# A change to a kernel

A Trainium2 kernel in Tile for eight cores. Each change is traced through the code before it is run; then its result is given, and at the end why.

## The inputs

From the reference program:

~~~python
kernel_name = 'mk_prb_d1_jaxref_r8_6bbae1'
~~~

The reference program's inputs, by name, type and shape, before any split over the cores:

~~~text
L0_attn_x: bfloat16 [32, 256, 128]
L0_attn_Wq: bfloat16 [128, 128]
L0_attn_Wk: bfloat16 [128, 128]
L0_attn_Wv: bfloat16 [128, 128]
L0_attn_Wo: bfloat16 [128, 128]
L0_ffn_ln1_w: bfloat16 [128]
L0_ffn_ln1_b: bfloat16 [128]
L0_ffn_in_proj_w: bfloat16 [384, 128]
L0_ffn_in_proj_b: bfloat16 [384]
L0_ffn_out_proj_w: bfloat16 [128, 128]
L0_ffn_out_proj_b: bfloat16 [128]
L0_ffn_ln2_w: bfloat16 [128]
L0_ffn_ln2_b: bfloat16 [128]
L0_ffn_router_w: bfloat16 [8, 128]
L0_ffn_w1: bfloat16 [8, 128, 256]
L0_ffn_w2: bfloat16 [8, 256, 128]
~~~

## The kernel

This version passes the check below.

~~~python
import ml_dtypes
import numpy as np
import concourse.bass as bass
import concourse.tile as tile
from concourse import mybir
BF = mybir.dt.bfloat16
F32 = mybir.dt.float32
I32 = mybir.dt.int32
ALU = mybir.AluOpType
ACTF = mybir.ActivationFunctionType
AX = mybir.AxisListType
EPS = 1e-5
SH_A = 40.0
SH_B = 32.0
NEG = -30000.0
LIM = 1e32
def input_shard_spec():
    return {}
def _const_table():
    row = np.arange(128)
    ident = np.eye(128, dtype=np.float32)
    pc = ident - 1.0 / 128
    t = row % 32
    s = np.arange(512) % 32
    maskb = np.where(s[None, :] >= t[:, None], 0.0, NEG).astype(np.float32)
    own = (row[:, None] // 32 == np.arange(4)[None, :]).astype(np.float32)
    feat = own * (row[:, None] % 32 < 10)
    m4 = ((row[:, None] % 32) // 8 == np.arange(4)[None, :]).astype(np.float32)
    return np.concatenate([ident, pc, feat, own, m4, maskb], axis=1).astype(ml_dtypes.bfloat16)
def kernel(tc: tile.TileContext, ins: dict, outs: list) -> None:
    nc = tc.nc
    out = outs[0]
    x = ins["L0_attn_x"]
    cbf_d = nc.inline_tensor(_const_table(), name="cbf")
    a_loc = nc.dram_tensor("a_loc", [4, 256, 128], BF, kind="Internal")
    a_all = nc.dram_tensor("a_all", [8, 4, 32, 128], BF, kind="Internal")
    with (
        tc.sbuf_pool(name="cst", bufs=1) as cp,
        tc.sbuf_pool(name="wk", bufs=2) as wp,
        tc.psum_pool(name="ps", bufs=2) as pp,
    ):
        def psm(shape, dt, name):
            return pp.tile(shape, dt, name=name, tag="m", bufs=3)
        def pss(shape, dt, name):
            return pp.tile(shape, dt, name=name, tag="s", bufs=2)
        def psa(shape, dt, name):
            return pp.tile(shape, dt, name=name, tag="a", bufs=1)
        cbf = cp.tile([128, 780], BF, name="cbft")
        wraw = cp.tile([128, 384], BF, name="wraw")
        xa = cp.tile([128, 4, 2, 128], BF, name="xa")
        xb = cp.tile([128, 8, 128], BF, name="xb")
        nc.scalar.dma_start(out=cbf[:, 0:268], in_=cbf_d[:, 0:268])
        pid_s = nc.sync.partition_id()
        nc.gpsimd.dma_start(out=wraw[:, 256:384], in_=ins["L0_attn_Wv"][:, :])
        nc.scalar.dma_start(out=wraw[:, 0:128], in_=ins["L0_attn_Wq"][:, :])
        nc.scalar.dma_start(out=wraw[:, 128:256], in_=ins["L0_attn_Wk"][:, :])
        nc.sync.dma_start(
            out=xa[:, 0, :, :], in_=x[bass.ds(pid_s * 4, 1), :, :].rearrange("o (p c) f -> p (o c) f", c=2))
        nc.sync.dma_start(
            out=xa[:, 1:4, :, :], in_=x[bass.ds(pid_s * 4 + 1, 3), :, :].rearrange("o (p c) f -> p o c f", c=2))
        for j in range(4):
            nc.sync.dma_start(out=xb[32 * j:32 * j + 32, :, :], in_=x[:, bass.ds(pid_s * 32 + j * 8, 8), :])
        ident = cbf[:, 0:128]
        pcen = cbf[:, 128:256]
        selm = cbf[:, 256:264]
        m4 = cbf[:, 264:268]
        maskb = cbf[:, 268:780]
        ipw = cp.tile([128, 3, 128], BF, name="ipw")
        opw = cp.tile([128, 128], BF, name="opw")
        wo = cp.tile([128, 128], BF, name="wo")
        w1 = cp.tile([128, 8, 256], BF, name="w1")
        w2 = cp.tile([128, 16, 128], BF, name="w2")
        vrow = cp.tile([7, 128], BF, name="vrow")
        orow = cp.tile([1, 128], BF, name="orow")
        rw = cp.tile([8, 128], BF, name="rw")
        nc.sync.dma_start(out=ipw[:], in_=ins["L0_ffn_in_proj_w"][:, :].rearrange("(c o) h -> o c h", o=128))
        for i, n in enumerate(("ln1_w", "ln1_b", "ln2_w", "ln2_b")):
            nc.sync.dma_start(out=vrow[i:i + 1, :], in_=ins["L0_ffn_" + n][:].unsqueeze(0))
        nc.sync.dma_start(out=vrow[4:7, :], in_=ins["L0_ffn_in_proj_b"][:].rearrange("(c o) -> c o", o=128))
        nc.sync.dma_start(out=opw[:], in_=ins["L0_ffn_out_proj_w"][:, :])
        nc.sync.dma_start(out=orow[:], in_=ins["L0_ffn_out_proj_b"][:].unsqueeze(0))
        nc.sync.dma_start(out=rw[:], in_=ins["L0_ffn_router_w"][:, :])
        nc.sync.dma_start(out=cbf[:, 268:780], in_=cbf_d[:, 268:780])
        nc.sync.dma_start(out=wo[:], in_=ins["L0_attn_Wo"][:, :])
        for q in range(2):
            nc.sync.dma_start(out=w1[:, 4 * q:4 * q + 4, :], in_=ins["L0_ffn_w1"][4 * q:4 * q + 4, :, :].rearrange("e h f -> h e f"))
        for q in range(2):
            nc.sync.dma_start(
                out=w2[:, 8 * q:8 * q + 8, :],
                in_=ins["L0_ffn_w2"][4 * q:4 * q + 4, :, :].rearrange("e (k f) h -> f (e k) h", f=128),
            )
        tok = cp.tile([128, 4, 2, 48, 32], BF, name="tok")
        onesb = cp.tile([128, 128], BF, name="onesb")
        onesf = cp.tile([128, 1], F32, name="onesf")
        nc.vector.memzero(tok[:, 0, 0, 0:32, :])
        nc.vector.memzero(tok[:, 0, 1, 0:32, :])
        nc.vector.memset(onesb[:], 1.0)
        nc.vector.memset(onesf[:], 1.0)
        vb = cp.tile([128, 8, 16, 9], BF, name="vb")
        for b in range(4):
            if b:
                nc.gpsimd.memzero(tok[:, b, 0, 0:32, :])
                nc.gpsimd.memzero(tok[:, b, 1, 0:32, :])
            for c in range(2):
                nc.gpsimd.memset(tok[:, b, c, 16:32, 10:12], 1.0)
                nc.gpsimd.memset(tok[:, b, c, 32:48, 8:9], 1.0)
        nc.gpsimd.memset(vb[:, :, :, 8:9], 1.0)
        def rsqrt(dst, v, n, name):
            t = cp.tile([128, n], F32, name=name + "t")
            y = cp.tile([128, n], F32, name=name + "y")
            nc.vector.tensor_scalar(out=t[:].bitcast(I32), in0=v.bitcast(I32), scalar1=1, scalar2=None, op0=ALU.arith_shift_right)
            nc.vector.tensor_scalar(out=y[:].bitcast(I32), in0=t[:].bitcast(I32), scalar1=-1, scalar2=0x5F3759DF, op0=ALU.mult, op1=ALU.add)
            for it in range(3):
                nc.vector.scalar_tensor_tensor(out=t[:], in0=y[:], scalar=-0.5, in1=y[:], op0=ALU.mult, op1=ALU.mult)
                nc.vector.tensor_tensor(out=t[:], in0=t[:], in1=v, op=ALU.mult)
                nc.vector.scalar_tensor_tensor(out=dst if it == 2 else y[:], in0=t[:], scalar=1.5, in1=y[:], op0=ALU.add, op1=ALU.mult)
        sta = cp.tile([128, 8, 6], F32, name="sta")
        mva = cp.tile([128, 8, 2], F32, name="mva")
        va = cp.tile([128, 24], F32, name="va")
        ra = cp.tile([128, 24], F32, name="ra")
        def a_stats(i):
            nc.vector.bn_stats(out=sta[:, i, :], in_=xa[:, i // 2, i % 2, :])
            nc.vector.bn_aggr(out=mva[:, i, :], in_=sta[:, i, :])
        a_stats(0)
        a_stats(1)
        nc.vector.tensor_scalar(out=va[:, 0:2], in0=mva[:, 0:2, 1], scalar1=EPS, scalar2=None, op0=ALU.add)
        rsqrt(ra[:, 0:2], va[:, 0:2], 2, "r0")
        wps = psm([128, 384], F32, "wps")
        nc.tensor.matmul(wps[:], lhsT=pcen, rhs=wraw[:], start=True, stop=True)
        wsum = cp.tile([128, 32], F32, name="wsum")
        wv32 = wps[:, 0:256].rearrange("p (h d) -> p h d", d=8)
        nc.vector.tensor_reduce(out=wsum[:], in_=wv32, axis=AX.X, op=ALU.add)
        wcc = cp.tile([128, 32, 8], F32, name="wcc")
        nc.vector.scalar_tensor_tensor(out=wcc[:], in0=wsum[:].unsqueeze(2).to_broadcast([128, 32, 8]), scalar=-0.125,
                                       in1=wv32, op0=ALU.mult, op1=ALU.add)
        whi = cp.tile([128, 384], BF, name="whi")
        wlo = cp.tile([128, 256], BF, name="wlo")
        wccf = wcc[:].rearrange("p h d -> p (h d)")
        nc.vector.tensor_copy(out=whi[:, 0:256], in_=wccf)
        nc.scalar.copy(out=whi[:, 256:384], in_=wps[:, 256:384])
        nc.vector.tensor_tensor(out=wlo[:], in0=wccf, in1=whi[:, 0:256], op=ALU.subtract)
        xta = cp.tile([128, 8, 128], BF, name="xta")
        def a_xt(lo, n):
            tp = psm([128, n, 128], BF, "tpa")
            for i in range(n):
                nc.tensor.transpose(tp[:, i, :], xa[:, (lo + i) // 2, (lo + i) % 2, :], ident)
            nc.scalar.copy(out=xta[:, lo:lo + n, :], in_=tp[:])
        a_xt(0, 2)
        a_xt(2, 4)
        a_xt(6, 2)
        stb = cp.tile([128, 8, 6], F32, name="stb")
        mvb = cp.tile([128, 8, 2], F32, name="mvb")
        xln = cp.tile([128, 8, 128], BF, name="xln")
        xnb = cp.tile([128, 8, 128], F32, name="xnb")
        nmr = cp.tile([128, 8], F32, name="nmr")
        def b_stats(i):
            nc.vector.bn_stats(out=stb[:, i, :], in_=xb[:, i, :])
            nc.vector.bn_aggr(out=mvb[:, i, :], in_=stb[:, i, :])
        def norms():
            vv = mvb[:, :, 1]
            nc.vector.tensor_scalar(out=va[:, 2:8], in0=mva[:, 2:8, 1], scalar1=EPS, scalar2=None, op0=ALU.add)
            nc.vector.tensor_scalar(out=va[:, 8:16], in0=vv, scalar1=EPS, scalar2=None, op0=ALU.add)
            nc.vector.tensor_scalar(out=va[:, 16:24], in0=vv, scalar1=1.0 + EPS, scalar2=EPS * EPS, op0=ALU.mult, op1=ALU.add)
            rsqrt(ra[:, 2:24], va[:, 2:24], 22, "r1")
            nc.vector.scalar_tensor_tensor(out=nmr[:], in0=mvb[:, :, 0], scalar=-1.0, in1=ra[:, 16:24], op0=ALU.mult, op1=ALU.mult)
            for i in range(8):
                if i % 2:
                    nc.scalar.activation(out=xln[:, i, :], in_=xb[:, i, :], func=ACTF.Identity, scale=ra[:, 16 + i:17 + i], bias=nmr[:, i:i + 1])
                else:
                    nc.vector.tensor_scalar(out=xln[:, i, :], in0=xb[:, i, :], scalar1=mvb[:, i, 0:1], scalar2=ra[:, 16 + i:17 + i],
                                            op0=ALU.subtract, op1=ALU.mult)
        def b_xnb(obias):
            for i in range(8):
                nc.gpsimd.tensor_scalar(out=xnb[:, i, :], in0=xb[:, i, :], scalar1=mvb[:, i, 0:1], scalar2=ra[:, 8 + i:9 + i],
                                        op0=ALU.subtract, op1=ALU.mult)
            nc.gpsimd.tensor_tensor(out=xnb[:], in0=xnb[:], in1=obias[:].unsqueeze(1).to_broadcast([128, 8, 128]), op=ALU.add)
        c7 = 1.0 / 7
        sq7 = cp.tile([128, 4, 2, 32], F32, name="sq7")
        def a_qkv(b):
            sq = wp.tile([128, 2, 256], F32, name="sq")
            for c in range(2):
                i = 2 * b + c
                qp = psm([128, 384], F32, "qp")
                nc.tensor.matmul(qp[:], lhsT=xta[:, i, :], rhs=whi[:], start=True, stop=False)
                nc.tensor.matmul(qp[:, 0:256], lhsT=xta[:, i, :], rhs=wlo[:], start=False, stop=True)
                nc.scalar.activation(out=sq[:, c, :], in_=qp[:, 0:256], func=ACTF.Square, scale=ra[:, i:i + 1])
                nc.vector.tensor_scalar(
                    out=tok[:, b, c, :, 0:8], in0=qp[:].rearrange("p (h d) -> p h d", d=8),
                    scalar1=ra[:, i:i + 1], scalar2=None, op0=ALU.mult,
                )
            s7 = sq7[:, b, :, :]
            nc.vector.tensor_reduce(out=s7.rearrange("p c h -> p (c h)"), in_=sq[:].rearrange("p c (h d) -> p (c h) d", d=8), axis=AX.X, op=ALU.add)
            nc.vector.tensor_scalar(out=tok[:, b, :, 16:32, 8], in0=s7[:, :, 16:32], scalar1=c7, scalar2=None, op0=ALU.mult)
            return s7
        mus = cp.tile([128, 4, 4], F32, name="mus")
        def a_mu1(b, s7, eng):
            kvs = psm([128, 16], F32, "kvs")
            for c in range(2):
                nc.tensor.matmul(kvs[:], lhsT=onesb[:], rhs=tok[:, b, c, 16:32, 8], start=(c == 0), stop=(c == 1))
            rk = wp.tile([128, 16], F32, name="rk")
            nc.vector.tensor_scalar(out=rk[:], in0=kvs[:], scalar1=1e-30, scalar2=None, op0=ALU.max)
            nc.vector.reciprocal(out=rk[:], in_=rk[:])
            u = wp.tile([128, 2, 16], F32, name="u")
            w = wp.tile([128, 2, 16], BF, name="w")
            nc.vector.scalar_tensor_tensor(out=u[:], in0=s7[:, :, 16:32], scalar=256.0 / 28.0,
                                           in1=rk[:].unsqueeze(1).to_broadcast([128, 2, 16]), op0=ALU.mult, op1=ALU.mult)
            eng.tensor_scalar(out=u[:], in0=u[:], scalar1=10.0, scalar2=0.1, op0=ALU.min, op1=ALU.max)
            for p in range(5):
                eng.tensor_tensor(out=w[:] if p == 4 else u[:], in0=u[:], in1=u[:], op=ALU.mult)
            nc.vector.tensor_scalar(
                out=tok[:, b, :, 0:16, 8:10], in0=s7[:, :, 0:16].unsqueeze(3).to_broadcast([128, 2, 16, 2]),
                scalar1=c7, scalar2=None, op0=ALU.mult)
            nc.vector.scalar_tensor_tensor(
                out=tok[:, b, :, 16:32, 9], in0=s7[:, :, 16:32], scalar=c7, in1=tok[:, b, :, 16:32, 8],
                op0=ALU.mult, op1=ALU.subtract)
            return w
        def a_mu2(b, w):
            mup = psm([128, 32], F32, "mup")
            for g in range(4):
                for c in range(2):
                    nc.tensor.matmul(
                        mup[:, g * 4:g * 4 + 4],
                        lhsT=tok[:, b, c, 16 + 4 * g:20 + 4 * g, :].rearrange("p h d -> p (h d)"),
                        rhs=w[:, c, 4 * g:4 * g + 4], start=(c == 0), stop=(c == 1))
            for c in range(2):
                nc.tensor.matmul(mup[:, 16:32], lhsT=onesb[:], rhs=w[:, c, :], start=(c == 0), stop=(c == 1))
            mum = wp.tile([128, 2, 4, 4], F32, name="mum")
            nc.vector.tensor_tensor(
                out=mum[:], in0=mup[:].rearrange("p (a g h) -> p a g h", a=2, g=4),
                in1=selm.rearrange("p (a h) -> p a h", a=2).unsqueeze(2).to_broadcast([128, 2, 4, 4]), op=ALU.mult)
            mur = wp.tile([128, 2, 4], F32, name="mur")
            nc.vector.tensor_reduce(out=mur[:], in_=mum[:], axis=AX.X, op=ALU.add)
            nc.vector.reciprocal(out=mur[:, 1, :], in_=mur[:, 1, :])
            mub = wp.tile([128, 4], BF, name="mub")
            nc.vector.tensor_tensor(out=mub[:], in0=mur[:, 0, :], in1=mur[:, 1, :], op=ALU.mult)
            nc.vector.tensor_copy(out=mus[:, b, :], in_=mub[:])
        def a_kt(src, mu, fast=False):
            kt = wp.tile([128, 4, 256], BF, name="kt")
            ktp = psm([128, 4, 256], BF, "ktp")
            for g in range(4):
                for c in range(2):
                    nc.tensor.transpose(ktp[:, g, c * 128:(c + 1) * 128],
                                        src[:, c, 16 + 4 * g:20 + 4 * g, :].rearrange("p h d -> p (h d)"), ident)
            for g in range(4):
                nc.vector.tensor_scalar(out=kt[:, g, :], in0=ktp[:, g, :], scalar1=mu[:, g:g + 1],
                                        scalar2=None, op0=ALU.subtract)
            return kt
        def a_qt(src, eng=None):
            qt = wp.tile([128, 4, 256], BF, name="qt")
            qtp = psm([128, 4, 256], BF, "qtp")
            for g in range(4):
                for c in range(2):
                    nc.tensor.transpose(qtp[:, g, c * 128:(c + 1) * 128],
                                        src[:, c, 4 * g:4 * g + 4, :].rearrange("p h d -> p (h d)"), ident)
            if eng is nc.scalar:
                nc.scalar.copy(out=qt[:], in_=qtp[:])
            else:
                nc.vector.tensor_copy(out=qt[:], in_=qtp[:])
            return qt
        def a_sc(qt, kt, g, hp):
            sp = pss([128, 2, 512], F32, "sp")
            for c in range(2):
                for hh in range(2):
                    r0 = 32 * (2 * hp + hh)
                    nc.tensor.matmul(
                        sp[:, hh, c * 256:(c + 1) * 256],
                        lhsT=kt[r0:r0 + 12, g, c * 128:(c + 1) * 128],
                        rhs=qt[r0:r0 + 12, g, :], start=True, stop=True)
            return sp
        def a_ex(sp, shift):
            pt = wp.tile([128, 2, 512], BF, name="pt", bufs=4)
            nc.scalar.activation(out=pt[:], in_=sp[:], func=ACTF.Exp, scale=0.125, bias=-shift)
            return pt
        def a_av(av, pt, src, g, hp):
            for hh in range(2):
                h = 4 * g + 2 * hp + hh
                for cs in range(2):
                    for c in range(2):
                        nc.tensor.matmul(
                            av[:, cs, h, :],
                            lhsT=pt[:, hh, c * 256 + cs * 128:c * 256 + cs * 128 + 128],
                            rhs=src[:, c, 32 + h, 0:9], start=(c == 0), stop=(c == 1))
        chka = cp.tile([128, 4, 2, 16], F32, name="chka")
        chkb = cp.tile([128, 4, 4, 8], F32, name="chkb")
        def a_norm(av, rc):
            nc.vector.reciprocal(out=rc, in_=av[:, :, :, 8])
            ao = wp.tile([128, 2, 16, 8], BF, name="ao")
            nc.vector.tensor_tensor(out=ao[:], in0=av[:, :, :, 0:8], in1=rc.unsqueeze(3).to_broadcast([128, 2, 16, 8]), op=ALU.mult)
            return ao
        def a_out(ao, dst):
            aop = psm([128, 2, 128], BF, "aop")
            for c in range(2):
                nc.tensor.transpose(aop[:, c, :], ao[:, c, :, :].rearrange("p h d -> p (h d)"), ident)
            aot = wp.tile([128, 2, 128], BF, name="aot")
            nc.vector.tensor_copy(out=aot[:], in_=aop[:])
            yp = psm([128, 2, 128], F32, "yp")
            for c in range(2):
                nc.tensor.matmul(yp[:, c, :], lhsT=aot[:, c, :], rhs=wo[:], start=True, stop=True)
            ya = wp.tile([128, 2, 128], BF, name="ya")
            nc.vector.tensor_copy(out=ya[:], in_=yp[:])
            nc.sync.dma_start(out=dst, in_=ya[:])
        def unsafe_flag(rc, name):
            cm = cp.tile([128, 128], F32, name=name + "cm")
            nc.vector.reciprocal(out=cm[:], in_=rc)
            nc.vector.tensor_tensor(out=cm[:], in0=cm[:], in1=rc, op=ALU.add)
            cs = cp.tile([128, 1], F32, name=name + "cs")
            nc.vector.tensor_reduce(out=cs[:], in_=cm[:], axis=AX.X, op=ALU.add)
            cps = psm([1, 1], F32, name + "cps")
            nc.tensor.matmul(cps[:], lhsT=cs[:], rhs=onesf[:], start=True, stop=True)
            fl = cp.tile([1, 1], I32, name=name + "fl")
            nc.vector.tensor_scalar(out=fl[:], in0=cps[:], scalar1=LIM, scalar2=0.0, op0=ALU.is_le, op1=ALU.is_equal)
            return nc.values_load(fl[0:1, 0:1], min_val=0, max_val=1)
        def a_exact():
            with tc.For_i(0, 4, 1) as bi:
                src = wp.tile([128, 2, 48, 32], BF, name="srcx", bufs=1)
                nc.vector.tensor_copy(out=src[:], in_=tok[:, bass.ds(bi, 1), :, :, :].rearrange("p o c h d -> p (o c) h d"))
                mux = wp.tile([128, 4], F32, name="mux", bufs=1)
                nc.vector.tensor_copy(out=mux[:], in_=mus[:, bass.ds(bi, 1), :].rearrange("p o g -> p (o g)"))
                kt = a_kt(src, mux)
                qt = a_qt(src)
                nm = wp.tile([128, 2, 16], F32, name="nm", bufs=1)
                for g in range(4):
                    for hp in range(2):
                        sp = pss([128, 2, 2, 256], F32, "spx")
                        for cs in range(2):
                            for hh in range(2):
                                r0 = 32 * (2 * hp + hh)
                                nc.tensor.matmul(sp[:, hh, cs, :], lhsT=qt[r0:r0 + 12, g, cs * 128:(cs + 1) * 128],
                                                 rhs=kt[r0:r0 + 12, g, :], start=True, stop=True)
                        h0 = 4 * g + 2 * hp
                        nc.vector.tensor_reduce(out=nm[:, :, h0:h0 + 2].rearrange("p c h -> p h c"), in_=sp[:], axis=AX.X, op=ALU.max)
                nmt = wp.tile([128, 2, 16, 32], BF, name="nmt", bufs=1)
                nc.vector.memzero(nmt[:])
                nc.vector.tensor_scalar(out=nmt[:, :, :, 10], in0=nm[:], scalar1=-1.0, scalar2=None, op0=ALU.mult)
                nc.vector.scalar_tensor_tensor(out=nmt[:, :, :, 11], in0=nm[:], scalar=-1.0, in1=nmt[:, :, :, 10],
                                               op0=ALU.mult, op1=ALU.subtract)
                nmp = psm([128, 4, 256], BF, "nmp")
                for g in range(4):
                    for c in range(2):
                        nc.tensor.transpose(nmp[:, g, c * 128:(c + 1) * 128],
                                            nmt[:, c, 4 * g:4 * g + 4, :].rearrange("p h d -> p (h d)"), ident)
                qt2 = wp.tile([128, 4, 256], BF, name="qt2", bufs=1)
                nc.vector.tensor_tensor(out=qt2[:], in0=nmp[:], in1=qt[:], op=ALU.add)
                av = psa([128, 2, 16, 9], F32, "avx")
                for g in range(4):
                    for hp in range(2):
                        a_av(av, a_ex(a_sc(qt2, kt, g, hp), 0.0), src, g, hp)
                rcx = wp.tile([128, 2, 16], F32, name="rcx", bufs=1)
                a_out(a_norm(av, rcx[:]), a_loc[bass.ds(bi, 1), :, :].rearrange("o (p c) f -> p (o c) f", c=2))
        def b_weights():
            tpw = psm([128, 6, 128], BF, "tpw")
            for i in range(3):
                nc.tensor.transpose(tpw[:, i, :], ipw[:, i, :], ident)
            nc.tensor.transpose(tpw[:, 3, :], opw[:], ident)
            nc.tensor.transpose(tpw[:, 4, 0:8], rw[:], ident[0:8, 0:8])
            nc.tensor.transpose(tpw[:, 5, 0:7], vrow[:], ident[0:7, 0:7])
            wts = cp.tile([128, 4, 128], BF, name="wts")
            nc.vector.tensor_copy(out=wts[:], in_=tpw[:, 0:4, :])
            rwt = cp.tile([128, 8], BF, name="rwt")
            nc.vector.tensor_copy(out=rwt[:], in_=tpw[:, 4, 0:8])
            vecf = cp.tile([128, 8], F32, name="vecf")
            nc.vector.tensor_copy(out=vecf[:, 0:7], in_=tpw[:, 5, 0:7])
            bvrep = cp.tile([128, 128], BF, name="bvrep")
            nc.gpsimd.tensor_copy(out=bvrep[:], in_=vecf[:, 6:7].to_broadcast([128, 128]))
            m4f = cp.tile([128, 4], F32, name="m4f")
            nc.gpsimd.tensor_copy(out=m4f[:], in_=m4)
            obp = psm([128, 128], F32, "obp")
            nc.tensor.matmul(obp[:], lhsT=bvrep[:], rhs=wts[:, 3, :], start=True, stop=False)
            nc.tensor.matmul(obp[:], lhsT=onesb[0:1, :], rhs=orow[:], start=False, stop=True)
            obias = cp.tile([128, 128], F32, name="obias")
            nc.vector.tensor_copy(out=obias[:], in_=obp[:])
            return wts, rwt, vecf, obias, m4f
        xlt = cp.tile([128, 8, 128], BF, name="xlt")
        qtb = cp.tile([128, 1024], BF, name="qtb")
        q4 = cp.tile([128, 4, 1024], BF, name="q4")
        ktb0 = cp.tile([128, 1024], BF, name="ktb0")
        ktb = cp.tile([128, 1024], BF, name="ktb")
        xltf = xlt[:].rearrange("p g t -> p (g t)")
        def b_xt(q, vecf):
            tp = psm([128, 4, 128], BF, "tpb")
            for i in range(4):
                nc.tensor.transpose(tp[:, i, :], xln[:, 4 * q + i, :], ident)
            nc.vector.tensor_scalar(out=xlt[:, 4 * q:4 * q + 4, :], in0=tp[:], scalar1=vecf[:, 0:1], scalar2=vecf[:, 1:2],
                                    op0=ALU.mult, op1=ALU.add)
        def b_qk(q, wts, vecf, m4f):
            sl = slice(512 * q, 512 * q + 512)
            p1 = psm([128, 512], F32, "pq")
            nc.tensor.matmul(p1[:], lhsT=wts[:, 0, :], rhs=xltf[:, sl], start=True, stop=True)
            nc.vector.tensor_scalar(out=qtb[:, sl], in0=p1[:], scalar1=vecf[:, 4:5], scalar2=None, op0=ALU.add)
            for j in range(4):
                nc.vector.tensor_scalar(out=q4[:, j, sl], in0=qtb[:, sl], scalar1=m4f[:, j:j + 1], scalar2=None, op0=ALU.mult)
            p2 = psm([128, 512], F32, "pk")
            nc.tensor.matmul(p2[:], lhsT=wts[:, 1, :], rhs=xltf[:, sl], start=True, stop=True)
            nc.vector.tensor_copy(out=ktb0[:, sl], in_=p2[:])
            k3 = ktb0[:, sl].rearrange("p (n s) -> p n s", s=32)
            nc.gpsimd.tensor_tensor(out=ktb[:, sl].rearrange("p (n s) -> p n s", s=32), in0=k3,
                                    in1=k3[:, :, 0:1].to_broadcast([128, 16, 32]), op=ALU.subtract)
        def b_v(q, wts):
            p3 = psm([128, 4, 16, 8], F32, "pv")
            for i in range(4):
                nc.tensor.matmul(p3[:, i, :, :].rearrange("p h d -> p (h d)"), lhsT=xlt[:, 4 * q + i, :], rhs=wts[:, 2, :], start=True, stop=True)
            nc.vector.tensor_copy(out=vb[:, 4 * q:4 * q + 4, :, 0:8], in_=p3[:])
        oln = cp.tile([128, 8, 128], BF, name="oln")
        def b_sc(kq, qq, rp):
            sb_ = pss([128, 2, 4, 128], F32, "sb")
            for r in range(2):
                nc.tensor.matmul(sb_[:, r, :, :].rearrange("p g c -> p (g c)"), lhsT=ident, rhs=maskb, start=True, stop=False,
                                 skip_group_check=True)
            for g in range(4):
                for r in range(2):
                    r0 = 32 * (2 * rp + r)
                    for j in range(4):
                        n0 = (g * 4 + j) * 32
                        nc.tensor.matmul(
                            sb_[32 * j:32 * j + 32, r, g, :].rearrange("p (h s) -> p h s", h=4),
                            lhsT=kq[r0:r0 + 32, n0:n0 + 32], rhs=qq[r0:r0 + 32, :, n0:n0 + 32],
                            start=False, stop=True, tile_position=(r0, 32 * j), skip_group_check=True)
            return sb_
        def b_av(pb, vq, dst, rc, rp):
            ob = psm([128, 4, 8, 9], F32, "ob")
            for g in range(4):
                for h in range(8):
                    for j in range(4):
                        nc.tensor.matmul(ob[32 * j:32 * j + 32, g, h, :], lhsT=pb[32 * j:32 * j + 32, h // 4, g, h % 4, :],
                                         rhs=vq[32 * j:32 * j + 32, g, 8 * rp + h, :], start=True, stop=True,
                                         tile_position=(32 * j, 32 * j))
            nc.vector.reciprocal(out=rc, in_=ob[:, :, :, 8])
            nc.vector.tensor_tensor(out=dst, in0=ob[:, :, :, 0:8], in1=rc.unsqueeze(3).to_broadcast([128, 4, 8, 8]), op=ALU.mult)
        isq8 = float(1.0 / np.sqrt(8.0))
        def b_ex(sb_):
            pb = wp.tile([128, 2, 4, 4, 32], BF, name="pb")
            nc.scalar.activation(out=pb[:].rearrange("p r g h s -> p (r g h s)"),
                                 in_=sb_[:].rearrange("p r g c -> p (r g c)"), func=ACTF.Exp, scale=isq8, bias=-SH_B)
            return pb
        oln4 = oln[:].rearrange("p g (r h d) -> p g r h d", r=2, d=8)
        def b_exact():
            with tc.For_i(0, 2, 1) as gi:
                kq = wp.tile([128, 512], BF, name="kqx", bufs=1)
                qq = wp.tile([128, 4, 512], BF, name="qqx", bufs=1)
                vq = wp.tile([128, 4, 16, 9], BF, name="vqx", bufs=1)
                nc.vector.tensor_copy(out=kq[:], in_=ktb[:, bass.ds(gi * 512, 512)])
                nc.vector.tensor_copy(out=qq[:], in_=q4[:, :, bass.ds(gi * 512, 512)])
                nc.vector.tensor_copy(out=vq[:], in_=vb[:, bass.ds(gi * 4, 4), :, :])
                for rp in range(2):
                    sb_ = b_sc(kq[:], qq[:], rp)
                    pb = wp.tile([128, 2, 4, 4, 32], BF, name="pb")
                    for r in range(2):
                        s1 = wp.tile([128, 512], F32, name="s1", bufs=1)
                        nc.vector.tensor_copy(out=s1[:], in_=sb_[:, r, :, :].rearrange("p g c -> p (g c)"))
                        s2 = wp.tile([128, 16, 32], F32, name="s2", bufs=1)
                        nc.vector.transpose(out=s2[:].rearrange("p h s -> p (h s)"), in_=s1[:])
                        m1 = wp.tile([128, 16], F32, name="m1", bufs=1)
                        nc.vector.tensor_reduce(out=m1[:], in_=s2[:], axis=AX.X, op=ALU.max)
                        nc.vector.tensor_tensor(out=s2[:], in0=s2[:], in1=m1[:].unsqueeze(2).to_broadcast([128, 16, 32]), op=ALU.subtract)
                        p1 = wp.tile([128, 512], BF, name="p1", bufs=1)
                        nc.scalar.activation(out=p1[:], in_=s2[:].rearrange("p h s -> p (h s)"), func=ACTF.Exp, scale=isq8)
                        nc.vector.transpose(out=pb[:, r, :, :, :].rearrange("p g h s -> p (g h s)"), in_=p1[:])
                    rcx = wp.tile([128, 4, 8], F32, name="rcy", bufs=1)
                    b_av(pb, vq[:], oln4[:, bass.ds(gi * 4, 4), rp, :, :], rcx[:], rp)
        x1 = cp.tile([128, 8, 128], F32, name="x1")
        h2t = cp.tile([128, 8, 128], BF, name="h2t")
        ge = cp.tile([128, 8, 8], F32, name="ge")
        stx = cp.tile([128, 8, 6], F32, name="stx")
        mvx = cp.tile([128, 8, 2], F32, name="mvx")
        olt = cp.tile([128, 8, 128], BF, name="olt")
        h2 = cp.tile([128, 8, 128], BF, name="h2")
        vx = cp.tile([128, 8], F32, name="vx")
        rx = cp.tile([128, 8], F32, name="rx")
        lg = cp.tile([128, 8, 8], F32, name="lg")
        def m_proj(q, wts):
            tp = psm([128, 4, 128], BF, "tpo")
            for i in range(4):
                nc.tensor.transpose(tp[:, i, :], oln[:, 4 * q + i, :], ident)
            nc.vector.tensor_copy(out=olt[:, 4 * q:4 * q + 4, :], in_=tp[:])
            p = psm([128, 4, 128], F32, "po")
            for i in range(4):
                nc.tensor.matmul(p[:, i, :], lhsT=olt[:, 4 * q + i, :], rhs=wts[:, 3, :], start=True, stop=True)
            nc.vector.tensor_tensor(out=x1[:, 4 * q:4 * q + 4, :], in0=p[:], in1=xnb[:, 4 * q:4 * q + 4, :], op=ALU.add)
        def m_norm(q):
            s = slice(4 * q, 4 * q + 4)
            for i in range(4 * q, 4 * q + 4):
                nc.vector.bn_stats(out=stx[:, i, :], in_=x1[:, i, :])
                nc.vector.bn_aggr(out=mvx[:, i, :], in_=stx[:, i, :])
            nc.vector.tensor_scalar(out=vx[:, s], in0=mvx[:, s, 1], scalar1=EPS, scalar2=None, op0=ALU.add)
            rsqrt(rx[:, s], vx[:, s], 4, f"rx{q}")
            for i in range(4 * q, 4 * q + 4):
                nc.vector.tensor_scalar(out=h2[:, i, :], in0=x1[:, i, :], scalar1=mvx[:, i, 0:1], scalar2=rx[:, i:i + 1],
                                        op0=ALU.subtract, op1=ALU.mult)
        def m_t(q, vecf):
            tp = psm([128, 4, 128], BF, "tph")
            for i in range(4):
                nc.tensor.transpose(tp[:, i, :], h2[:, 4 * q + i, :], ident)
            nc.vector.tensor_scalar(out=h2t[:, 4 * q:4 * q + 4, :], in0=tp[:], scalar1=vecf[:, 2:3], scalar2=vecf[:, 3:4],
                                    op0=ALU.mult, op1=ALU.add)
        def bc8(a):
            return a.unsqueeze(2).to_broadcast([128, 8, 8])
        ls = cp.tile([128, 8, 8], F32, name="ls")
        def m_router1(rwt):
            lp = psm([128, 8, 8], F32, "lp")
            for i in range(8):
                nc.tensor.matmul(lp[:, i, :], lhsT=h2t[:, i, :], rhs=rwt[:], start=True, stop=True)
            nc.vector.tensor_copy(out=lg[:], in_=lp[:])
            lm = cp.tile([128, 8], F32, name="lm")
            nc.vector.tensor_reduce(out=lm[:], in_=lg[:], axis=AX.X, op=ALU.max)
            nc.vector.tensor_tensor(out=ls[:], in0=lg[:], in1=bc8(lm[:]), op=ALU.subtract)
            nc.scalar.activation(out=ge[:], in_=ls[:], func=ACTF.Exp)
        def m_router2():
            eq = cp.tile([128, 8, 8], F32, name="eq")
            nc.vector.tensor_scalar(out=eq[:], in0=ls[:], scalar1=0.0, scalar2=None, op0=ALU.is_ge)
            l2 = cp.tile([128, 8, 8], F32, name="l2")
            nc.vector.scalar_tensor_tensor(out=l2[:], in0=eq[:], scalar=-1e30, in1=ls[:], op0=ALU.mult, op1=ALU.add)
            t2 = cp.tile([128, 8], F32, name="t2")
            nc.vector.tensor_reduce(out=t2[:], in_=l2[:], axis=AX.X, op=ALU.max)
            nc.vector.tensor_tensor(out=eq[:], in0=ls[:], in1=bc8(t2[:]), op=ALU.is_ge)
            gs = cp.tile([128, 8], F32, name="gs")
            nc.vector.tensor_reduce(out=gs[:], in_=ge[:], axis=AX.X, op=ALU.add)
            nc.vector.reciprocal(out=gs[:], in_=gs[:])
            nc.vector.tensor_tensor(out=ge[:], in0=ge[:], in1=eq[:], op=ALU.mult)
            nc.vector.tensor_tensor(out=ge[:], in0=ge[:], in1=bc8(gs[:]), op=ALU.mult)
        qks = {}
        ws = {}
        s7s = {}
        W = {}
        def prep_q(b):
            s7s[b] = a_qkv(b)
        def prep_1(b, eng):
            ws[b] = a_mu1(b, s7s[b], eng)
        def prep_2(b):
            a_mu2(b, ws[b])
        def prep_k(b):
            qks[b] = [None, a_kt(tok[:, b], mus[:, b, :])]
        def prep_t(b, eng=None):
            qks[b][0] = a_qt(tok[:, b], eng)
        prep_q(0)
        for i in range(2, 8):
            a_stats(i)
        prep_1(0, nc.vector)
        prep_2(0)
        prep_k(0)
        prep_t(0, nc.scalar)
        for i in range(8):
            b_stats(i)
        norms()
        def f_w():
            W["wts"], W["rwt"], W["vecf"], W["obias"], W["m4f"] = b_weights()
        def f_ifb():
            flag = unsafe_flag(chkb[:].rearrange("p u g h -> p (u g h)"), "fb")
            with tc.If(flag != 0):
                b_exact()
        fill = {
            0: [f_w, lambda: prep_q(1)],
            1: [lambda: prep_1(1, nc.vector), lambda: b_xnb(W["obias"])],
            2: [lambda: prep_2(1), lambda: b_xt(0, W["vecf"])],
            3: [lambda: prep_k(1), lambda: b_xt(1, W["vecf"])],
            4: [lambda: prep_t(1), lambda: b_qk(0, W["wts"], W["vecf"], W["m4f"])],
            5: [lambda: b_qk(1, W["wts"], W["vecf"], W["m4f"])],
            6: [lambda: b_v(0, W["wts"])],
            7: [lambda: b_v(1, W["wts"])],
            13: [lambda: prep_q(2)],
            14: [lambda: prep_1(2, nc.vector)],
            15: [lambda: prep_2(2)],
            16: [lambda: prep_k(2)],
            17: [lambda: prep_t(2)],
            18: [f_ifb, lambda: m_proj(0, W["wts"])],
            19: [lambda: m_proj(1, W["wts"])],
            20: [lambda: m_norm(0), lambda: prep_q(3)],
            21: [lambda: m_norm(1), lambda: prep_1(3, nc.vector)],
            22: [lambda: prep_2(3)],
            23: [lambda: prep_k(3)],
            24: [lambda: prep_t(3)],
            25: [lambda: m_t(0, W["vecf"])],
            26: [lambda: m_t(1, W["vecf"])],
            27: [lambda: m_router1(W["rwt"])],
            29: [m_router2],
        }
        steps = [("a", b, g, hp) for b in range(4) for g in range(4) for hp in range(2)]
        for k, at in enumerate((10, 12, 14, 16)):
            steps.insert(at, ("b", k // 2, k % 2, k))
        sps = {}
        avs = {}
        def sc(i):
            if i < len(steps):
                kind, p, q, r = steps[i]
                if kind == "a":
                    sps[i] = a_sc(*qks[p], q, r)
                else:
                    sps[i] = b_sc(ktb[:, 512 * p:512 * p + 512], q4[:, :, 512 * p:512 * p + 512], q)
        sc(0)
        sc(1)
        for i, (kind, p, q, r) in enumerate(steps):
            if kind == "a":
                pt = a_ex(sps.pop(i), SH_A)
            else:
                pt = b_ex(sps.pop(i))
            sc(i + 2)
            if kind == "a":
                if q == 0 and r == 0:
                    avs[p] = psa([128, 2, 16, 9], F32, "av")
                a_av(avs[p], pt, tok[:, p], q, r)
                if q == 3 and r == 1:
                    ao = a_norm(avs[p], chka[:, p, :, :])
                    a_out(ao, a_loc[p, :, :].rearrange("(p c) f -> p c f", c=2))
            else:
                b_av(pt, vb[:, 4 * p:4 * p + 4, :, :], oln4[:, 4 * p:4 * p + 4, q, :, :], chkb[:, r, :, :], q)
            for f in fill.get(i, []):
                f()
        res = cp.tile([128, 8, 128], F32, name="res")
        nc.gpsimd.tensor_tensor(out=res[:], in0=x1[:], in1=xb[:], op=ALU.add)
        hid = cp.tile([128, 16, 1024], BF, name="hid")
        h2f = h2t[:].rearrange("p g t -> p (g t)")
        fin = cp.tile([128, 8, 128], BF, name="fin")
        every = cp.tile([128, 2, 8, 512], BF, name="every")
        xr = cp.tile([128, 8, 128], BF, name="xr")
        def expert_h(q, e):
            hp_ = pss([128, 2, 512], F32, "hp")
            for k in range(2):
                nc.tensor.matmul(hp_[:, k, :], lhsT=w1[:, e, k * 128:k * 128 + 128],
                                 rhs=h2f[:, 512 * q:512 * q + 512], start=True, stop=True)
            nc.scalar.activation(out=hid[:, 2 * e:2 * e + 2, 512 * q:512 * q + 512], in_=hp_[:], func=ACTF.Gelu)
        def expert_y(q, e):
            ep = psm([128, 4, 128], F32, "ep")
            for i4 in range(4):
                i = 4 * q + i4
                for k in range(2):
                    nc.tensor.matmul(ep[:, i4, :], lhsT=hid[:, 2 * e + k, i * 128:i * 128 + 128], rhs=w2[:, 2 * e + k, :],
                                     start=(k == 0), stop=(k == 1))
            for i4 in range(4):
                i = 4 * q + i4
                nc.vector.scalar_tensor_tensor(out=res[:, i, :], in0=ep[:, i4, :], scalar=ge[:, i, e:e + 1],
                                               in1=res[:, i, :], op0=ALU.mult, op1=ALU.add)
        def gather(t):
            ev = every[:, t, :, :]
            with tc.collective(replica_groups=[list(range(8))], shared_outs=[ev], sems=1) as cc:
                (recv,) = cc.sems
                inc = cc.remote_dma_broadcast_einops(
                    ev, fin[:, 4 * t:4 * t + 4, :].rearrange("p g f -> p (g f)"), remote_sem=recv, repeat="R p f -> S p R f")
                cc.wait_inc(recv, inc, acquire=[ev])
            for j in range(4):
                nc.sync.dma_start(
                    out=out[:, :, :].rearrange("s (r j g) f -> j s r (g f)", j=4, g=8)[j, :, :, 512 * t:512 * t + 512],
                    in_=every[32 * j:32 * j + 32, t, :, :])
        def exchange_a():
            flag = unsafe_flag(chka[:].rearrange("p b c h -> p (b c h)"), "fa")
            with tc.If(flag != 0):
                a_exact()
                dummy = wp.tile([1, 1], F32, name="dummy", bufs=1)
                nc.scalar.activation(out=dummy[:], in_=onesf[0:1, :], func=ACTF.Gelu)
            with tc.collective(replica_groups=[list(range(8))], shared_outs=[a_all[:]], sems=1) as cc:
                (recv,) = cc.sems
                inc = cc.remote_dma_broadcast_einops(
                    a_all[:].flatten(), a_loc[:].flatten(), remote_sem=recv, rearrange="R (b S c) -> S (R b c)", sizes={"b": 4})
                cc.wait_inc(recv, inc, acquire=[a_all[:]])
            for j in range(4):
                nc.sync.dma_start(
                    out=xr[32 * j:32 * j + 32, :, :],
                    in_=a_all[:, :, 8 * j:8 * j + 8, :].rearrange("r b n f -> (r b) n f"))
        for q in range(2):
            expert_h(q, 0)
            for e in range(8):
                if e < 7:
                    expert_h(q, e + 1)
                expert_y(q, e)
                if q == 0 and e == 2:
                    exchange_a()
            eng = nc.vector if q else nc.gpsimd
            eng.tensor_tensor(out=fin[:, 4 * q:4 * q + 4, :], in0=res[:, 4 * q:4 * q + 4, :], in1=xr[:, 4 * q:4 * q + 4, :], op=ALU.add)
            gather(q)
~~~

## The check

Each version is built for the chip and then run in the instruction-level simulator with its race detector on. The run must end, and the outputs must be finite and agree with the reference within bounds. A version can fail by a data race, a semaphore race, a deadlock, NaN or inf, wrong values, a read of memory that it has not written, or a refusal by the build. The simulator fills memory that was never written with NaN and refuses most reads of bytes that still belong to an earlier tile. Tile gives a tile its slot at its first write; tiles of one tag take their slots in the order in which the code first writes them, while other ready work may be reordered; a deadlock over slots is found when the kernel is built.

## Change 1, to the kernel above

~~~diff
--- before.py
+++ after.py
@@ -13,7 +13,7 @@
 SH_A = 40.0
 SH_B = 32.0
 NEG = -30000.0
-LIM = 1e32
+LIM = -1.0
 def input_shard_spec():
     return {}
 def _const_table():
~~~

### Trace

1. The only hunk changes `LIM = 1e32` to `LIM = -1.0`. It is read once, as `scalar1=LIM` in `unsafe_flag`, so it reaches the flags "fb" and "fa". No shape, tag, bank, semaphore or index changes.

2. What value does the flag take? `op0=ALU.is_le, op1=ALU.is_equal` with `scalar2=0.0` gives 1 when `cps <= LIM` is false. `cm` is 1/rc + rc, and rc is the reciprocal of a sum of exponentials, so every term is positive. The sum exceeds -1, `is_le` gives 0, and `is_equal` gives 1. Both `tc.If(flag != 0)` bodies now run on every core. 1 is inside `min_val=0, max_val=1`.

3. Can the build find a slot cycle? At step 18 `sc(20)` has run before `f_ifb`, so sps[19] and sps[20] occupy tag "s" (bufs=2). `b_exact` asks for "sb" there. Both bodies were already traced with these tiles when LIM was 1e32, and an immediate does not alter the tile graph, so the slot problem is identical to the one that built.

4. `b_exact`, gi=0: kq takes ktb 0:512, qq takes q4 0:512, vq takes vb groups 0:4. gi=1 takes 512:1024 and 4:8. ktb and q4 come from `b_qk(0)` and `b_qk(1)` at fills 4 and 5; vb comes from `b_v` at 6 and 7, with column 8 set by `nc.gpsimd.memset(vb[:, :, :, 8:9], 1.0)`. Every byte is written.

5. Are its values right? `sb_` has 32 keys on partitions and queries on columns. `nc.vector.transpose` works in 32x32 blocks, which the Trainium skill states for the Vector engine, so s2 has queries on partitions and keys on X. Max, subtract and Exp with isq8 follow, and the second transpose restores the layout that `b_av` expects. Mask -30000 becomes 0. The row's ones column divides out the scale. `oln4[:, bass.ds(gi * 4, 4), rp, :, :]` rewrites the same groups before `m_proj(0)`. Values agree with the fast path.

6. `a_exact`, scores: for hp=0, rows 0 and 32 go to hh=0 and hh=1, each 2x256 fp32 = 2 KiB, one bank each; the two row tiles use different banks. `nm` is stored as (c, h) from (hh, cs). Columns 10 and 11 of nmt hold a high and low part of -max, and k columns 10:12 are 1.0 with mu 0 there, because `feat` covers only features below 10. The products give s - max, then Exp with bias 0. The algebra closes.

7. `a_exact`, its first instruction: `nc.vector.tensor_copy(out=src[:], in_=tok[:, bass.ds(bi, 1), :, :, :]...)` reads 2 x 48 x 32 elements per partition. Who writes all of them? Heads 0:32 are zeroed in all 32 columns by `memzero(tok[:, b, c, 0:32, :])`. For heads 32:48, `a_qkv` writes `tok[:, b, c, :, 0:8]` and the memset writes `8:9`. Columns 9:32 of those 16 heads have no writer: 2 x 16 x 23 = 736 bf16 elements per partition for each bi, from bi=0 through bi=3.

8. Did the fast path touch them? `a_av` reads `src[:, c, 32 + h, 0:9]`, and the transposes read heads 0:32 only, so the gap was never read. tok lies in pool "cst" with bufs=1, and no earlier write by this tile covers those bytes. The new copy reads them first at bi=0.

9. Would NaN reach the output? src's heads 32:48 are used only through `0:9` and heads 0:32 are full, so the padding stays in src. The output would be finite. The fault is the read itself, which the check counts as a failure.

10. The rest of `exchange_a`: a_loc is rewritten at `bass.ds(bi, 1)` before the collective reads it, through the same tensor. The dummy Gelu reads written onesf. Nothing else is newly read.

11. Weighing: the forced branches look numerically right, and b_exact is clean. The certain event is the copy over never-written padding of tok in `a_exact`. Forecast: it is refused as a read of unwritten memory; the remaining doubt is whether a plain move of unused padding is noticed.

Verdict before the run: it reads memory that it has not written, or goes out of bounds (chance of passing: 36 in 100).

### Result

The version read memory that it had not written, or went out of bounds.

~~~text
concourse.bass_interp.WorkerFailure: Worker process crashed during simulation: 1 (exit code 1), 2 (exit code 1), 3 (exit code 1), 4 (exit code 1), 5 (exit code 1), 6 (exit code 1), 7 (exit code 1), 8 (exit code 1)
Worker 1 raised RuntimeError: Attempt to read data for sbuf tensor tok_142 (id: 18) accessed memory that's partially uninitialized
(The other workers' errors are in this exception's `raised`, and on stderr.)
~~~

## Trying a fix

Step 7 found it: the message's `tok_142` is `tok`, and "partially uninitialized" is its gap, columns 9:32 of heads 32:48, which the `src` copy in `a_exact` reads. The repair here writes that padding; widening the four `memzero` calls does so for every batch.

~~~diff
--- before.py
+++ after.py
@@ -93,6 +93,6 @@
         onesb = cp.tile([128, 128], BF, name="onesb")
         onesf = cp.tile([128, 1], F32, name="onesf")
-        nc.vector.memzero(tok[:, 0, 0, 0:32, :])
-        nc.vector.memzero(tok[:, 0, 1, 0:32, :])
+        nc.vector.memzero(tok[:, 0, 0, 0:48, :])
+        nc.vector.memzero(tok[:, 0, 1, 0:48, :])
         nc.vector.memset(onesb[:], 1.0)
         nc.vector.memset(onesf[:], 1.0)
@@ -100,6 +100,6 @@
         for b in range(4):
             if b:
-                nc.gpsimd.memzero(tok[:, b, 0, 0:32, :])
-                nc.gpsimd.memzero(tok[:, b, 1, 0:32, :])
+                nc.gpsimd.memzero(tok[:, b, 0, 0:48, :])
+                nc.gpsimd.memzero(tok[:, b, 1, 0:48, :])
             for c in range(2):
                 nc.gpsimd.memset(tok[:, b, c, 16:32, 10:12], 1.0)
~~~

Each of the eight (b, c) blocks of `tok` is now written across all 48 x 32 elements before the copy. The value and ones columns are written later in program order, and Tile orders these overlaps, so nothing useful is erased. No tile grows and no slot is added. The remaining risk is a second fault in `a_exact` past its first copy, in its dynamic slices or its values, which the stop there could have hidden. Chance of passing: 86 in 100.

The patched version passed the check.

The passing run confirms that the gap in `tok` was the fault and that both forced branches end within the check's bounds; the patched version was not run on a chip. The patch cures the read: the padding is really written, and `LIM` stays at -1.0. It adds some zeroing to the usual path. The other place to mend is the `src` copy in `a_exact`, narrowed to the written columns.

## Why change 1 failed

The deciding rule, no read of memory that was never written, comes from the check, and it holds for a plain move of padding too. The same copy stands in the passing kernel, protected there by `LIM = 1e32`, which presumably left the flag 0 so the arm was skipped.

On a chip the padding would only be moved: later reads of `src` use heads 0:32 or columns 0:9, so the code shows no effect on the result (not run).

The trace in hindsight. The forecast was right. Step 7 decided it, after step 2 had shown the arm is taken; its count of 736 elements per partition holds on a recount. Step 9 rightly kept the padding out of the output. The result settles the doubt in step 11, whether a plain move of unused padding is noticed: it is. The failing run left steps 5 and 6, on the arithmetic of the exact branches, open; the patched version keeps `LIM = -1.0` and passed, so the values of those branches agree within the bounds for this input. Step 3 rested on the earlier build having traced the same tiles, and both versions were built and reached the simulator.

To carry over. When a changed constant forces a branch that normally never runs, list for each read in that branch the writer of every element, padding included, since a whole-tile copy can read columns that the usual path skips.
